# A change to a kernel

A Trainium2 kernel in raw Bass. Each change is traced through the code before it is run; then its result is given, and at the end why.

## The inputs

From the reference program:

~~~python
kernel_name = 'mk_metaformer_d1_conv_nchw512_r4_dc0041'
~~~

The reference program's inputs, by name, type and shape:

~~~text
x: float32 [16, 128, 28, 28]
L0_conv_dw_w: float32 [128, 1, 3, 3]
L0_conv_dw_b: float32 [128]
L0_conv_bn1_g: float32 [128]
L0_conv_bn1_b: float32 [128]
L0_conv_bn1_m: float32 [128]
L0_conv_bn1_v: float32 [128]
L0_conv_pw_w: float32 [128, 128, 1, 1]
L0_conv_pw_b: float32 [128]
L0_conv_bn2_g: float32 [128]
L0_conv_bn2_b: float32 [128]
L0_conv_bn2_m: float32 [128]
L0_conv_bn2_v: float32 [128]
L0_ffn_Wr: float32 [128, 8]
L0_ffn_W1: float32 [8, 128, 512]
L0_ffn_b1: float32 [8, 512]
L0_ffn_W2: float32 [8, 512, 128]
L0_ffn_b2: float32 [8, 128]
~~~

## The kernel

This version passes the check below. Parts that the changes do not touch are left out, as marked.

~~~python
from contextlib import ExitStack
import concourse.bass as bass
from concourse import mybir
ALU = mybir.AluOpType
ACT = mybir.ActivationFunctionType
AX_X = mybir.AxisListType.X
F32 = mybir.dt.float32
F16 = mybir.dt.float16
I32 = mybir.dt.int32
U32 = mybir.dt.uint32
ds = bass.ds
B, C, H, W = 16, 128, 28, 28
HW = H * W
P = 112
TPI = HW // P
TILES = B * TPI
N = B * HW
E, F, CAP = 8, 512, 1024
SB = CAP // 128
FT = F // 128
ROW = C + E
HALF = HW // 2
LINES = H // 2
PW = W + 2
HS = CAP // 2
# ... lines 26 to 28 left out
PE_TAPS = 4
TAPS = [(dy, dx) for dy in range(3) for dx in range(3)]
DVE_TAPS = len(TAPS) - PE_TAPS
# ... lines 32 to 36 left out
BUFS = 4
ENDS = 4
def steps(eng, step):
    for pair in range(LOOP_FIRST):
# ... lines 41 to 45 left out
    for pair in range(LOOP_END, LAST_PAIR):
        for u in range(2):
            step(pair, u)
def image(pair, u, lag):
    o = u - lag
    img, use = pair * 2 + o, pair + o // 2
    active = not isinstance(pair, int) or 0 <= img < B
    return active, img, o % 2, use
def since(number, first):
    return not isinstance(number, int) or number >= first
def build(nc, x, dw_w, dw_b, bn1_g, bn1_b, bn1_m, bn1_v, pw_w, pw_b, bn2_g, bn2_b, bn2_m, bn2_v,
# ... lines 57 to 61 left out
    with ExitStack() as ctx:
        def sb(name, shape, dt=F32):
            return ctx.enter_context(nc.sbuf_tensor(name, shape, dt))
        def sem(name):
            return ctx.enter_context(nc.semaphore(name))
# ... lines 67 to 72 left out
        psA, psB, psC, psD = (ctx.enter_context(nc.psum_tensor(f"ps{n}", [128, 2, 512], F32)) for n in "ABCD")
# ... lines 74 to 76 left out
        before = sb("before", [P, P])
# ... lines 78 to 85 left out
        eps_c = sb("eps_c", [128, 1])
        eps_t = sb("eps_t", [128, 1])
        warm = sb("warm", [128, 1])
        zero_rows = sb("zero_rows", [P, TPI * C])
        prm = sb("prm", [128, 10])
        fold = sb("fold", [128, 12])
# ... lines 92 to 96 left out
        wr_raw = sb("wr_raw", [128, E])
        wr_c = sb("wr_c", [128, E])
        b1_raw = sb("b1_raw", [E * FT, 128])
        b1_T = sb("b1_T", [128, E * FT])
        b2_raw = sb("b2_raw", [E, 128])
        b2_T = sb("b2_T", [128, E])
        x_in = sb("x_in", [128, 2, HW])
# ... lines 104 to 113 stand in the diff
        limits = sb("limits", [128, 2])
        keep1 = sb("keep1", [128, 2])
        keep2 = sb("keep2", [128, 2])
        x1 = sb("x1", [128, 2, HW])
        x1_all = sb("x1_all", [128, N])
        rows = sb("rows", [P, 2, TPI * ROW])
        logits = sb("logits", [P, TILES * E])
        dist = sb("dist", [128, HW])
        junk = conv[:, :, :].rearrange("c q n -> c (q n)").bitcast(mybir.dt.bfloat16).rearrange("c (k n) -> c k n", n=HW)
        exps = sb("exps", [128, HW])
# ... lines 124 to 127 left out
        odd_dist = sb("odd_dist", [128, HW], I32)
        signs = sb("signs", [128, HW], mybir.dt.bfloat16)
# ... lines 130 to 159 left out
        picked_in = [picked[:, 0, :, :], picked[:, 1, :, :]] + [
            spare[:, :, :].rearrange("s q n -> s (q n)")[:, 0:SB * ROW].rearrange("s (b r) -> s b r", r=ROW)
            for spare in (x_in, x_res)]
# ... lines 163 to 167 left out
        y_rows = sb("y_rows", [128, 2, SB, C])
        y_in = [ln_tok[:, 0, :], ln_tok[:, 1, :], x_pad[0:P, 0, 0:TPI * C], x_pad[0:P, 1, 0:TPI * C]]
        o_img = [act2[:, 0:1, :], act2[:, 1:2, :], act1[:, 0:1, :], act1[:, 1:2, :]]
        end_regions = (psB, psD, psA, psC)
        x_pad_v = x_pad[:, :, :].rearrange("c q (h w) -> c q h w", w=PW)
        ln_tiles = psA[0:P, :, :].rearrange("p a (t c) -> p (a t) c", c=C)
        row_tiles = psD[0:P, :, :].rearrange("p a (t c) -> p (a t) c", c=C)
        def ln_region(img):
            return row_tiles if isinstance(img, int) and img in (1, 3) else ln_tiles
        last_tiles = psC[0:P, :, :].rearrange("p a (t c) -> p (a t) c", c=C)
        def row_region(img):
            if isinstance(img, int) and img == B - 1:
                return last_tiles
            return ln_tiles if isinstance(img, int) and img == B - 3 else row_tiles
        hidden_bank = [psB[:, 0, :], psB[:, 1, :], psC[:, 0, :], psC[:, 1, :]]
        def logit_region(img):
            return row_region(img)[:, TPI, 0:TPI * E].rearrange("p (t e) -> p t e", e=E)
        s_ident, s_avg = sem("ident_ready"), sem("avg_ready")
        s_prm, s_w = sem("params_loaded"), sem("weights_loaded")
        s_cz, s_const = sem("eps_ready"), sem("consts_ready")
# ... lines 188 to 202 stand in the diff
            "search_turned", "search_math", "exps_summed", "candidates", "counted", "totals", "rounds"))
        s_ltt, s_ltc = sem("logits_turned"), sem("logits_T_ready")
        s_tie1, s_pm, s_own, s_g, s_idx = (sem(n) for n in (
            "ties_before", "slot_math", "tile_ranks_ready", "slot_ranks", "slots_found"))
        s_gat = [[sem(f"rows_gathered_h{h}_{k}") for k in range(BUFS)] for h in range(2)]
        s_sca = pair_of("rows_scattered")
        s_w1, s_w2 = pair_of("w1_loaded"), pair_of("w2_loaded")
        s_pt, s_ptc, s_l1, s_gelu, s_l2, s_yb, s_bt, s_yr = (sem(n) for n in (
            "picked_turned", "picked_T_ready", "hidden_sums", "hidden_ready", "out_sums", "out_biased", "out_turned", "out_rows"))
# ... lines 212 to 219 stand in the diff
        block = ctx.enter_context(nc.Block())
        PM = 10
        @block.sync
        def _(sp):
            def load_x(img, q):
                sp.dma_start(x_in[:, q:q + 1, :], x_d[:, ds(img, 1), :]).then_inc(s_xin[q], 16)
            load_x(0, 0)
# ... lines 227 to 237 stand in the diff
                    if since(img, 2):
                        sp.wait_ge(s_x1, img - 1)
                    sp.dma_start(x_res[:, q:q + 1, :], x_d[:, ds(img, 1), :]).then_inc(s_xres[q], 16)
                    if isinstance(img, int) and img == 0:
                        sp.wait_ge(s_const, 1)
                    sp.dma_start(y_t[:, ds(img, 1), :, :].rearrange("p i t c -> p (i t) c"),
                                 zero_rows[:, :].rearrange("p (t c) -> p t c", c=C)).then_inc(s_yz, 16)
                on, img, q, use = image(pair, u, 5)
                if on:
                    sp.wait_ge(s_rl, img + 1)
                    sp.wait_ge(s_n3, img + 1)
                    sp.dma_start(rows_t[:, ds(img, 1), :, :].rearrange("p i t c -> p (i t) c"),
                                 rows[:, q, :].rearrange("p (t c) -> p t c", c=ROW)).then_inc(s_rows[q], 16)
                on, img, q, use = image(pair, u, 3)
                if on:
                    sp.wait_ge(s_x1, img + 1)
                    sp.dma_start(x1_all[:, ds(img * HW, HW)], x1[:, q, :]).then_inc(s_x1c[q], 16)
            steps(sp, step)
            def load_w(e, q):
                sp.dma_start(w1[:, q:q + 1, :], w1_d[:, ds(e, 1), :]).then_inc(s_w1[q], 16)
                sp.dma_start(w2[:, q, :].rearrange("p (t d) -> p t d", d=C),
                             w2_d[:, ds(e, 1), :, :].rearrange("p e t d -> p (e t) d")).then_inc(s_w2[q], 16)
            for q in range(2):
                load_w(q, q)
            for e in range(2, E):
                sp.wait_ge(s_l2, (e - 1) * 2)
                load_w(e, e % 2)
            sp.wait_ge(s_sca[0], 16 * SB * E // 2)
# ... lines 266 to 280 left out
        def _(pool):
# ... lines 282 to 332 left out
            for q in range(2):
                pool.wait_ge(s_rows[q], 16 * B // 2)
# ... lines 335 to 354 left out
            scatter(7)
        @block.scalar
        def _(act):
            act.dma_start(pw_raw[:, :], pw_w.rearrange("o c h w -> o (c h w)")).then_inc(s_w, 16)
            act.dma_start(wr_raw[:, :], Wr).then_inc(s_w, 16)
            act.dma_start(b1_raw[:, :], b1.rearrange("e (t f) -> (e t) f", f=128)).then_inc(s_w, 16)
# ... lines 361 to 373 stand in the diff
                        ins = nc.scalar.activation(rows[:, q5, t * ROW:t * ROW + C], row_region(img5)[:, t, :], ACT.Identity,
                                                   bias=row_sm[:, 6, t:t + 1], scale=row_sm[:, 5, t:t + 1])
                    ins.then_inc(s_n3, 1)
                def second_activation():
                    if since(img3, 2):
                        act.wait_ge(s_x1, img3 - 1)
                    for h in range(2):
                        act.wait_ge(s_pw, img3 * 2 + h + 1)
                        nc.scalar.activation(act2[:, q3, h * HALF:(h + 1) * HALF], psB[:, h, 0:HALF], ACT.Relu,
                                             bias=fold[:, 9:10], scale=fold[:, 5:6]).then_inc(s_h2, 1)
                    if since(img3, 1):
                        act.wait_ge(s_kp2, img3)
                    if on2 and since(img2, 1):
                        act.wait_ge(s_sg1, img2)
                    act.wait_ge(s_h2, img3 * 2 + 2)
                    nc.scalar.activation(signs[:, :], act2[:, q3, :], ACT.Sign, bias=limits[:, 1:2],
                                         accum_out=keep2[:, 0:1]).then_inc(s_sg2, 1)
                def first_signs():
                    if since(img2, 1):
                        act.wait_ge(s_kp1, img2)
                    if on3:
                        act.wait_ge(s_sg2, img3 + 1)
                    act.wait_ge(s_h1, img2 + 1)
                    nc.scalar.activation(signs[:, :], act1[:, q2, :], ACT.Sign, bias=limits[:, 0:1],
                                         accum_out=keep1[:, 0:1]).then_inc(s_sg1, 1)
                def first_activation():
                    if isinstance(img2, int) and img2 == 0:
                        act.wait_ge(s_setup, 1)
                    act.wait_ge(s_tap, img2 + 1)
                    if since(img2, 2):
                        act.wait_ge(s_pw, img2 * 2 - 2)
                    nc.scalar.activation(act1[:, q2, :], conv[:, q2, :], ACT.Relu,
                                         bias=fold[:, 8:9], scale=fold[:, 4:5]).then_inc(s_h1, 1)
                ending = not image(pair, u, 1)[0]
                if ending and on3:
                    second_activation()
                if ending and on2:
                    first_activation()
# ... lines 412 to 430 stand in the diff
                        for t in tiles:
                            ins = nc.scalar.activation(ln_tok[:, q, t * C:(t + 1) * C], ln_region(img)[:, t, :], ACT.Identity,
                                                       bias=ln_sm[:, 6, t:t + 1], scale=ln_sm[:, 5, t:t + 1])
                        ins.then_inc(s_n1, 1)
                    if isinstance(img, int) and img == 0:
                        act.wait_ge(s_wps, 1)
# ... lines 437 to 449 stand in the diff
                    if since(img, 2):
                        act.wait_ge(s_tap, img - 1)
                        act.wait_ge(s_conv, img * 2 - 2)
                    for a, (lo, n) in enumerate(((0, 16), (16, 12))):
# ... lines 454 to 459 stand in the diff
            def count_signs(r, last=False):
                act.wait_ge(s_cand, r + 1)
                for column, lo in ((3, 0),) if last else ((3, 0), (2, HALF)):
                    value = 0 if last else column
                    ins = nc.scalar.activation(signs[:, lo:HW] if column == 3 else signs2[:, :], odd_dist[:, lo:HW].bitcast(F32),
                                               ACT.Sign, bias=cand[:, value:value + 1].bitcast(F32), scale=-1.0,
                                               accum_out=sign_sum[:, column:column + 1])
                ins.then_inc(s_sgn, 1)
# ... lines 468 to 471 left out
            nc.scalar.activation(warm[:, :], eps_c[:, :], ACT.Exp)
            act.wait_ge(s_odd, 1)
            for k in range(UNROLL):
# ... lines 475 to 477 left out
                if k == 2:
                    act.wait_ge(s_sd, 3)
                    nc.scalar.activation(exps[:, :], dist[:, :], ACT.Exp, scale=-1.0, accum_out=zsum[:, :]).then_inc(s_se, 1)
# ... lines 481 to 497 left out
            def gelus(e, h, some=range(FT)):
                for f in some:
                    act.wait_ge(s_l1, e * (2 * FT) + (h * FT + f + 1))
                    act.sem_inc(s_act, 1)
                    nc.scalar.activation(hid[:, f, h * HS:(h + 1) * HS], hidden_bank[f], ACT.Gelu,
                                         bias=b1_T[:, ds(e * FT + f, 1)]).then_inc(s_gelu, 1)
# ... lines 504 to 532 left out
            with act.Fori(0, B // ENDS) as turn:
                for k in range(ENDS):
                    act.wait_ge(s_fa, turn * ENDS + k + 1)
                    act.dma_start(out_d[:, ds(turn * ENDS + k, 1), :], o_img[k]).then_inc(s_fo[k], 16)
        @block.tensor
        def _(pe):
            pe.wait_ge(s_ident, 1)
            def turn_weights():
                pe.wait_ge(s_avg, 1)
                pe.wait_ge(s_w, 64)
                nc.tensor.transpose(psB[:, 0, 0:128], pw_raw[:, :], ident[:, :])
                nc.tensor.transpose(psB[:, 0, 128:128 + E * FT], b1_raw[:, :], ident[0:E * FT, 0:E * FT])
                nc.tensor.transpose(psB[:, 0, 256:256 + E], b2_raw[:, :], ident[0:E, 0:E])
                nc.tensor.matmul(psB[:, 0, 384:384 + E], avg[:, :], wr_raw[:, :], start=True, stop=True).then_inc(s_wps, 1)
            def conv_half(img, q, h):
                if since(img, 1):
                    pe.wait_ge(s_taken, img * 2 + h - 1)
                for n in range(PE_TAPS):
                    dy, dx = TAPS[n]
                    y0 = h * LINES + dy
                    ins = nc.tensor.matmul(psC[:, h, 0:HALF].rearrange("c (h w) -> c h w", w=W), tap_diag[:, n, :],
                                           x_pad_v[:, q, y0:y0 + LINES, dx:dx + W],
                                           start=(n == 0), stop=(n == PE_TAPS - 1))
                ins.then_inc(s_conv, 1)
            def turn_x(img, q, use):
                pe.wait_ge(s_xin[q], use * 16 + 16)
                for a, tiles in enumerate(BANK_TILES):
                    if isinstance(img, int) and img in (2, 3):
                        pe.wait_ge(s_n1, img * 2 + a - 3)
                    elif since(img, 4):
                        pe.wait_ge(s_n1, img * 2 + a - 1)
# ... lines 564 to 580 stand in the diff
                    if isinstance(img1, int) and img1 == 0:
                        pe.wait_ge(s_setup, 1)
                    pe.wait_ge(s_pad, img1 * 2 + 1)
                    conv_half(img1, q1, 0)
                if on3:
                    pe.wait_ge(s_wm, img3 + 1)
                    if on1:
                        pe.wait_ge(s_pad, img1 * 2 + 2)
                    else:
                        pe.wait_ge(s_h2, img3 * 2)
# ... lines 591 to 593 left out
                on, img, q, use = image(pair, u, 4)
                if on:
                    if isinstance(img, int) and img == B - 3:
                        pe.wait_ge(s_n1, B * 2)
                    elif isinstance(img, int) and img == B - 1:
                        pe.wait_ge(s_taken, B * 2)
                    elif isinstance(img, int) and img == 0:
                        pe.wait_ge(s_n1, 8)
                    elif since(img, 1):
                        before_it = img - 1 if isinstance(img, int) and img > B - 3 else img
                        pe.wait_ge(s_n3, before_it)
                        pe.wait_ge(s_rl, before_it)
                    pe.wait_ge(s_x1, img + 1)
                    for t in range(TPI):
                        ins = nc.tensor.transpose(row_region(img)[:, t, :], x1[:, q, t * P:(t + 1) * P], ident[:, :])
                        if t == BANK_TILES[0][-1]:
                            ins.then_inc(s_t3, 1)
                    for t in range(TPI):
# ... lines 612 to 617 stand in the diff
                on, img, q, use = image(pair, u, 0)
                if on:
                    if on3:
                        pe.wait_ge(s_h2, img3 * 2 + 2)
                    elif since(img, 1):
                        pe.wait_ge(s_pad, img * 2)
                    else:
                        pe.wait_ge(s_setup, 1)
                    for a, tiles in enumerate(BANK_TILES):
                        pe.wait_ge(s_n1, img * 2 + a + 1)
                        for t in tiles:
                            ins = nc.tensor.transpose(psB[:, a, (t % 4) * P:(t % 4 + 1) * P],
                                                      ln_tok[:, q, t * C:(t + 1) * C], ident[0:P, 0:P])
                        ins.then_inc(s_t2, 1)
            steps(pe, step)
            pe.wait_ge(s_n3, B - 2)
            pe.wait_ge(s_rl, B)
            pe.wait_ge(s_h2, 2 * B)
            by_tile = logits[:, :].rearrange("p (t k) -> p t k", t=TPI)
            for t in range(TPI):
                ins = nc.tensor.transpose(psA[:, t // 4, (t % 4) * P:(t % 4 + 1) * P], by_tile[:, t, :], ident[0:P, 0:P])
            ins.then_inc(s_sp, 1)
# ... lines 640 to 643 left out
            pe.wait_ge(s_n3, B - 1)
            by_expert = logits[:, :].rearrange("p (k e) -> p e k", e=E)
            for a in range(2):
                for e in range(4 * a, 4 * a + 4):
                    ins = nc.tensor.transpose(psD[0:P, a, (e % 4) * P:(e % 4 + 1) * P], by_expert[:, e, :], ident[0:P, 0:P])
# ... lines 649 to 671 left out
            def slot_ranks(e):
                for b in range(SB):
                    if b % 4 == 0:
                        pe.wait_ge(s_own, e * 2 + (b // 4 + 1))
                    ins = nc.tensor.matmul(psD[:, b // 4, (b % 4) * 128:(b % 4) * 128 + P + 1], s_in[:, b * 128:(b + 1) * 128],
# ... lines 677 to 679 left out
            def turn_picked(e, h):
# ... lines 681 to 685 left out
                for b in range(4):
                    ins = nc.tensor.transpose(psA[:, h, b * 128:(b + 1) * 128], picked_in[e % BUFS][:, h * 4 + b, 0:C], ident[:, :])
# ... lines 688 to 708 left out
            def down(e, q, h):
                first = isinstance(e, int) and e == 0 and h == 0
                pe.wait_ge(s_gelu, FT if first else e * (2 * FT) + (FT + 3 + h))
                for f in range(FT):
                    ins = nc.tensor.matmul((psA if first else psC)[:, h, :], w2[:, q, f * C:(f + 1) * C], hid[:, f, h * HS:(h + 1) * HS],
                                           start=(f == 0), stop=(f == FT - 1))
                ins.then_inc(s_l2, 1)
            def back(e, h, another):
# ... lines 717 to 719 left out
                for b in range(4):
                    if b % 2 == 0:
                        pe.wait_ge(s_yb, 2 if first else e * 4 + (2 * h + b // 2 + 1))
                    ins = nc.tensor.transpose(psA[:, h, b * 128:(b + 1) * 128], y_T[:, h * HS + b * 128:h * HS + (b + 1) * 128], ident[:, :])
# ... lines 724 to 775 left out
            def turn_back(img, k, turn):
                pe.wait_ge(s_yl[k], turn * 16 + 16)
                if since(img, ENDS):
                    pe.wait_ge(s_fa, img - (ENDS - 1))
                for t in range(TPI):
                    ins = nc.tensor.transpose(end_regions[k][:, t // 4, (t % 4) * P:(t % 4 + 1) * P],
                                              y_in[k][:, t * C:(t + 1) * C], ident[0:P, 0:P])
                ins.then_inc(s_ft, 1)
            for k in range(ENDS):
                turn_back(k, k, 0)
            with pe.Fori(1, B // ENDS) as turn:
                for k in range(ENDS):
# ... lines 788 to 817 stand in the diff
                y0, lines = (h * LINES, LINES) if first else (0, H)
                o = conv[:, q, y0 * W:(y0 + lines) * W].rearrange("c (h w) -> c h w", w=W)
                acc = psC[:, h, 0:HALF].rearrange("c (h w) -> c h w", w=W) if first else o
                return nc.vector.scalar_tensor_tensor(o, x_pad_v[:, q, y0 + dy:y0 + dy + lines, dx:dx + W],
                                                      taps_w[:, PE_TAPS + n:PE_TAPS + n + 1], acc, ALU.mult, ALU.add)
            def first_tap(img, q, h):
                dve.wait_ge(s_conv, img * 2 + h + 1)
                if since(img, 2):
                    dve.wait_ge(s_h1, img - 1)
                tap(q, 0, h, True).then_inc(s_taken, 1)
            def later_tap(img, q, n):
                if n == 1:
                    dve.wait_ge(s_taken, img * 2 + 2)
                else:
                    dve.wait_ge(s_tapn, img * (DVE_TAPS - 2) + n - 1)
                tap(q, n, 0, False).then_inc(s_tapn if n < DVE_TAPS - 1 else s_tap, 1)
            pv = prm[:, 0:8].rearrange("c (n k) -> c k n", k=4)
            def setup_first():
                dve.wait_ge(s_prm, 16 * 11)
                nc.vector.tensor_scalar(fold[:, 0:2], pv[:, 3, :], BN_EPS, None, ALU.add).then_inc(s_bnv, 1)
                nc.vector.tensor_tensor(fold[:, 6:8], prm[:, 8:10], pv[:, 2, :], ALU.subtract).then_inc(s_tiny, 1)
            def setup_rest():
                dve.wait_ge(s_bns, 1)
                nc.vector.reciprocal(fold[:, 10:12], fold[:, 2:4]).then_inc(s_tiny, 1)
                dve.wait_ge(s_tiny, 2)
                nc.vector.tensor_tensor(fold[:, 4:6], fold[:, 10:12], pv[:, 0, :], ALU.mult).then_inc(s_tiny, 1)
                dve.wait_ge(s_tiny, 3)
                nc.vector.tensor_tensor(fold[:, 8:10], fold[:, 6:8], fold[:, 4:6], ALU.mult).then_inc(s_tiny, 1)
                dve.wait_ge(s_tiny, 4)
                nc.vector.tensor_tensor(fold[:, 8:10], fold[:, 8:10], pv[:, 1, :], ALU.add)
                dve.wait_ge(s_const, 1)
                for n in range(PE_TAPS):
                    nc.vector.tensor_scalar(tap_diag[:, n, :], ident[:, :], taps_w[:, n:n + 1], None, ALU.mult)
                nc.vector.tensor_scalar(mod_i[:, :], mod_i[:, :], E - 1, None, ALU.bitwise_and).then_inc(s_tiny, 1)
                nc.vector.tensor_scalar(cand[:, :], round_bits[:, :], 29, None, ALU.logical_shift_left).then_inc(s_cand, 1)
                nc.vector.tensor_scalar(round_bits[:, :], round_bits[:, :], 27, None, ALU.logical_shift_left).then_inc(s_bits, 1)
                nc.vector.tensor_scalar(part_i[:, 1:2], part_i[:, 0:1], B - 1, None, ALU.bitwise_and)
                nc.vector.tensor_scalar(part_i[:, 2:3], part_i[:, 0:1], 4, None, ALU.logical_shift_right).then_inc(s_tiny, 1)
                dve.wait_ge(s_tiny, 6)
                nc.vector.scalar_tensor_tensor(tile_col[:, :], part_i[:, 1:2], float(TPI), part_i[:, 2:3], ALU.mult, ALU.add)\
                    .then_inc(s_tiny, 1)
                dve.wait_ge(s_tiny, 7)
                nc.vector.tensor_scalar(before[:, :], tile_row[:, :], tile_col[:, :], None, ALU.is_gt)
                nc.vector.tensor_copy(s_abs[:, P:P + 1], tile_col[:, :])
                nc.vector.tensor_scalar(same_expert[:, :], mod_i[:, :], 0, None, ALU.is_equal)
                nc.vector.tensor_scalar(same16[:, :], mod_i[:, :], 0, None, ALU.is_equal)
                nc.vector.tensor_scalar(half_same[:, :], mod_i[:, :], 0, 0.5, ALU.is_equal, ALU.mult)
                dve.wait_ge(s_wps, 1)
                dve.wait_ge(s_wsb, 1)
                nc.vector.tensor_tensor(wr_c[:, :], wr_raw[:, :], psB[:, 0, 384:384 + E], ALU.subtract).then_inc(s_setup, 1)
            def step(pair, u):
                on0, img0, q0, _ = image(pair, u, 0)
                on1, img1, q1, _ = image(pair, u, 1)
                on2, img2, q2, _ = image(pair, u, 2)
                on3, img3, q3, use3 = image(pair, u, 3)
                on4, img4, q4, _ = image(pair, u, 4)
                on5, img5, q5, use5 = image(pair, u, 5)
                def keep_first():
                    dve.wait_ge(s_sg1, img3 + 1)
                    nc.vector.tensor_scalar(keep1[:, 1:2], keep1[:, 0:1], 0.5 - HW, None, ALU.is_gt).then_inc(s_kp1, 1)
                def mask_weights():
                    dve.wait_ge(s_kp1, img3 + 1)
                    if since(img3, 2):
                        dve.wait_ge(s_pw, img3 * 2 - 2)
# ... lines 882 to 899 stand in the diff
                    if since(img5, 2):
# ... lines 901 to 955 stand in the diff
            dve.wait_ge(s_sp, 1)
            nc.vector.reduce_max(bmax[:, 0:1], la, AX_X)
            nc.vector.reduce_max(bmax[:, 1:2], lb, AX_X).then_inc(s_sdi, 1)
            dve.wait_ge(s_sdi, 1)
            nc.vector.tensor_tensor(bmax[:, 0:1], bmax[:, 0:1], bmax[:, 1:2], ALU.max).then_inc(s_sd, 1)
            dve.wait_ge(s_sp, 2)
            nc.vector.tensor_reduce(mrow[:, 1, 0:E], psB[0:1, 0, 0:128].rearrange("a (i e) -> a e i", e=E), AX_X, ALU.max)\
                .then_inc(s_sdi, 1)
            dve.wait_ge(s_sdi, 2)
            nc.vector.tensor_copy(mrow[:, 2, :].rearrange("a (i e) -> a i e", e=E),
                                  mrow[:, 1, 0:E].unsqueeze(1).to_broadcast([1, B, E])).then_inc(s_sd, 1)
            dve.wait_ge(s_sp, 3)
            nc.vector.tensor_copy(mcol[:, :], psB[:, 0, 128:129]).then_inc(s_sdi, 1)
            dve.wait_ge(s_sdi, 3)
            nc.vector.tensor_scalar(dist[:, 0:4 * P], la, mcol[:, :], -1.0, ALU.subtract, ALU.mult)
            nc.vector.tensor_scalar(dist[:, 4 * P:HW], lb, mcol[:, :], -1.0, ALU.subtract, ALU.mult).then_inc(s_sd, 1)
            dve.wait_ge(s_sd, 3)
            nc.vector.tensor_scalar(odd_dist[:, :], dist[:, :].bitcast(I32), 1, None, ALU.bitwise_or).then_inc(s_odd, 1)
            def count(column, value, n, offset):
                return nc.vector.tensor_scalar(junk[:, column, 0:n], dist[:, 0:n], value.bitcast(F32), -offset, ALU.is_lt, ALU.add,
                                               accum_out=cnt[:, column:column + 1])
            sums = psA[:, 0, 0:4]
            def search_round(r):
                dve.wait_ge(s_cand, r + 1)
                count(1, cand[:, 1:2], HW, OFFSET)
# ... lines 981 to 1062 left out
            def bias_out(e, h):
# ... lines 1064 to 1067 left out
                for part in range(2):
                    lo = part * HS // 2
# ... lines 1070 to 1109 left out
            def add_up(img, k, turn):
# ... lines 1111 to 1113 left out
                for a, (lo, n) in enumerate(((0, 4 * P), (4 * P, 3 * P))):
                    ins = nc.vector.tensor_tensor(o_img[k][:, 0, lo:lo + n], end_regions[k][:, a, 0:n],
# ... lines 1116 to 1144 left out
~~~

## The check

Each version is built for the chip and then run in the instruction-level simulator with its race detector on. The run must end, and the outputs must be finite and agree with the reference within bounds. A version can fail by a data race, a semaphore race, a deadlock, NaN or inf, wrong values, a read of memory that it has not written, or a refusal by the build. The simulator fills memory that was never written with NaN and refuses most reads of bytes that still belong to an earlier tile.

## Change 1, to the kernel above

~~~diff
--- before.py
+++ after.py
@@ -104,10 +104,9 @@
         x_res = sb("x_res", [128, 2, HW])
         x_pad = sb("x_pad", [128, 2, (H + 2) * PW])
         ln_tok = sb("ln_tok", [P, 2, TPI * C])
-        ln_st = sb("ln_st", [P, TPI, 6])
-        ln_sm = sb("ln_sm", [P, 7, TPI])
-        row_st = sb("row_st", [P, TPI, 6])
-        row_sm = sb("row_sm", [P, 7, TPI])
+        st = sb("st", [P, 2 * TPI, 6])
+        sm = sb("sm", [P, 7, 2 * TPI])
+        ln_sm, row_sm = sm[:, :, 0:TPI], sm[:, :, TPI:2 * TPI]
         conv = sb("conv", [128, 2, HW])
         act1 = sb("act1", [128, 2, HW])
         act2 = sb("act2", [128, 2, HW])
@@ -188,15 +187,15 @@
         s_setup, s_tiny, s_bnv, s_bns, s_wps, s_wsb = (sem(n) for n in (
             "setup_ready", "setup_math", "bn_var", "bn_std", "weights_turned", "weights_ready"))
         s_xin, s_xres = pair_of("x_in_loaded"), pair_of("x_res_loaded")
-        s_t1, s_m1, s_mom1, s_std1, s_sc1, s_n1 = (sem(n) for n in (
-            "ln_tokens", "ln_math", "ln_moments", "ln_std", "ln_scale", "ln_normed"))
+        s_t1, s_m1, s_std1, s_n1 = (sem(n) for n in ("ln_tokens", "ln_stats", "ln_std", "ln_normed"))
+        s_ma, s_mb, s_mom, s_inv, s_sc = (sem(n) for n in ("sums_ready", "squares_ready", "moments", "inverses", "scales"))
         s_t2, s_pad, s_conv, s_taken, s_tap, s_h1, s_sg1, s_kp1, s_wm = (sem(n) for n in (
             "ln_channels", "padded", "conv_sums", "conv_taken", "taps_added", "act1_ready", "act1_signs", "keep1_ready", "pw_masked_ready"))
         s_pw, s_h2, s_sg2, s_kp2, s_x1 = (sem(n) for n in (
             "pw_sums", "act2_ready", "act2_signs", "keep2_ready", "x1_ready"))
         s_x1c = pair_of("x1_kept")
-        s_t3, s_m3, s_mom3, s_std3, s_sc3, s_n3, s_lg, s_rl = (sem(n) for n in (
-            "row_tokens", "row_math", "row_moments", "row_std", "row_scale", "row_normed", "logits_ready", "row_logits"))
+        s_t3, s_m3, s_std3, s_n3, s_rl = (sem(n) for n in (
+            "row_tokens", "row_stats", "row_std", "row_normed", "row_logits"))
         s_rows = pair_of("rows_stored")
         s_yz = sem("y_zeroed")
         s_sp, s_sd, s_se, s_cand, s_cnt, s_tot, s_rnd = (sem(n) for n in (
@@ -212,8 +211,8 @@
         s_ge, s_gt = sem("gate_exp"), sem("gate_ready")
         s_yl, s_fo = ([sem(f"{name}{k}") for k in range(ENDS)] for name in ("y_loaded", "out_stored"))
         s_ft, s_fa = sem("final_turned"), sem("final_added")
-        s_inv1, s_inv3, s_tapn, s_sdi, s_pd, s_odd, s_sgn = (sem(n) for n in (
-            "ln_inverse", "row_inverse", "inner_taps", "search_inner", "slot_count", "odd_dist_ready", "signs_summed"))
+        s_tapn, s_sdi, s_pd, s_odd, s_sgn = (sem(n) for n in (
+            "inner_taps", "search_inner", "slot_count", "odd_dist_ready", "signs_summed"))
         s_bits, s_nest, s_fit, s_end = (sem(n) for n in ("next_bits", "nested_ready", "fitting_ready", "search_end"))
         s_pool, s_act = sem("pool_past_waits"), sem("act_past_waits")
         ctx.enter_context(nc.allow_low_precision(reason="a partition's counts are whole numbers up to HW: fp16 holds them exactly"))
@@ -227,11 +226,11 @@
             for n, src in enumerate((bn1_g, bn1_b, bn1_m, bn1_v, bn2_g, bn2_b, bn2_m, bn2_v, dw_b, pw_b)):
                 sp.dma_start(prm[:, n:n + 1], src.rearrange("(c a) -> c a", a=1)).then_inc(s_prm, 16)
             sp.dma_start(taps_w[:, :], dw_w.rearrange("c a h w -> c (a h w)")).then_inc(s_prm, 16)
+            load_x(1, 1)
             def step(pair, u):
-                on, img, q, use = image(pair, u, -1)
+                on, img, q, use = image(pair, u, -2)
                 if on:
-                    if since(img, 2):
-                        sp.wait_ge(s_t1, img * 2 - 2)
+                    sp.wait_ge(s_t1, img * 2 - 2)
                     load_x(img, q)
                 on, img, q, use = image(pair, u, 2)
                 if on:
@@ -361,13 +360,21 @@
             act.dma_start(b2_raw[:, :], b2).then_inc(s_w, 16)
             act.wait_ge(s_cz, 1)
             nc.scalar.activation(warm[:, :], eps_c[:, :], ACT.Sqrt)
+            def ln_root(img):
+                nc.scalar.activation(ln_sm[:, 4, :], ln_sm[:, 3, :], ACT.Sqrt, bias=eps_c[0:P, :],
+                                     scale=1.0 / C).then_inc(s_std1, 1)
+            act.wait_ge(s_mom, 1)
+            ln_root(0)
+            act.wait_ge(s_bnv, 1)
+            nc.scalar.activation(fold[:, 2:4], fold[:, 0:2], ACT.Sqrt).then_inc(s_bns, 1)
             def step(pair, u):
+                onN, imgN, _, _ = image(pair, u, -1)
                 on2, img2, q2, _ = image(pair, u, 2)
                 on3, img3, q3, _ = image(pair, u, 3)
                 on5, img5, q5, use5 = image(pair, u, 5)
                 on, img, q, use = image(pair, u, 0)
                 def norm_rows():
-                    act.wait_ge(s_sc3, img5 + 1)
+                    act.wait_ge(s_sc, img5 + 6)
                     if since(img5, 2):
                         act.wait_ge(s_rows[q5], use5 * 16)
                     for t in range(TPI):
@@ -412,19 +419,10 @@
                     first_signs()
                 if on5:
                     norm_rows()
-                if on:
-                    if isinstance(img, int) and img == 0:
-                        act.wait_ge(s_cz, 1)
-                    act.wait_ge(s_mom1, img + 1)
-                    nc.scalar.activation(ln_sm[:, 4, :], ln_sm[:, 3, :], ACT.Sqrt, bias=eps_c[0:P, :],
-                                         scale=1.0 / C).then_inc(s_std1, 1)
-                    if isinstance(img, int) and img == 0:
-                        act.wait_ge(s_bnv, 1)
-                        nc.scalar.activation(fold[:, 2:4], fold[:, 0:2], ACT.Sqrt).then_inc(s_bns, 1)
-                if on3 and not ending:
+                if on3 and not on and not ending:
                     second_activation()
                 if on:
-                    act.wait_ge(s_sc1, img + 1)
+                    act.wait_ge(s_sc, img + 1)
                     if since(img, 2):
                         act.wait_ge(s_t2, img * 2 - 2)
                     for tiles in BANK_TILES:
@@ -437,13 +435,21 @@
                         nc.scalar.activation(pw_T[:, :], psB[:, 0, 0:128], ACT.Copy)
                         nc.scalar.activation(b1_T[:, :], psB[:, 0, 128:128 + E * FT], ACT.Copy)
                         nc.scalar.activation(b2_T[:, :], psB[:, 0, 256:256 + E], ACT.Copy).then_inc(s_wsb, 1)
+                if on3 and on:
+                    second_activation()
                 if on2 and not ending:
                     first_activation()
                 on4, img4, _, _ = image(pair, u, 4)
+                def roots():
+                    if onN:
+                        act.wait_ge(s_mom, imgN + 1)
+                        ln_root(imgN)
+                    if on4:
+                        act.wait_ge(s_mom, img4 + 6)
+                        nc.scalar.activation(row_sm[:, 4, :], row_sm[:, 3, :], ACT.Sqrt, bias=eps_t[0:P, :],
+                                             scale=1.0 / C).then_inc(s_std3, 1)
                 if on4:
-                    act.wait_ge(s_mom3, img4 + 1)
-                    nc.scalar.activation(row_sm[:, 4, :], row_sm[:, 3, :], ACT.Sqrt, bias=eps_t[0:P, :],
-                                         scale=1.0 / C).then_inc(s_std3, 1)
+                    roots()
                 if on:
                     if isinstance(img, int) and img == 0:
                         act.wait_ge(s_const, 1)
@@ -454,6 +460,8 @@
                         act.wait_ge(s_t2, img * 2 + a + 1)
                         nc.scalar.activation(x_pad_v[:, q, 1 + lo:1 + lo + n, 1:1 + W],
                                              psB[:, a, 0:n * W].rearrange("c (h w) -> c h w", w=W), ACT.Copy).then_inc(s_pad, 1)
+                if onN and not on4:
+                    roots()
                 if on2 and not ending:
                     first_signs()
             steps(act, step)
@@ -564,17 +572,13 @@
                     for t in tiles:
                         ins = nc.tensor.transpose(ln_region(img)[:, t, :], x_in[:, q, t * P:(t + 1) * P], ident[:, :])
                     ins.then_inc(s_t1, 1)
+            turn_x(0, 0, 0)
+            turn_weights()
             def step(pair, u):
-                on, img, q, use = image(pair, u, 0)
-                if on:
-                    if isinstance(img, int) and img < 4:
-                        if img == 0:
-                            turn_x(0, 0, 0)
-                            turn_weights()
-                        if img < 3:
-                            turn_x(img + 1, 1 - q, use + q)
-                    else:
-                        turn_x(img, q, use)
+                onN, imgN, qN, useN = image(pair, u, -1)
+                filling = isinstance(imgN, int) and imgN < 4
+                if filling:
+                    turn_x(imgN, qN, useN)
                 on1, img1, q1, use1 = image(pair, u, 1)
                 on3, img3, q, use = image(pair, u, 3)
                 if on1:
@@ -612,6 +616,8 @@
                         ins = nc.tensor.matmul(logit_region(img)[:, t, :], x1[:, q, t * P:(t + 1) * P], wr_c[:, :],
                                                start=True, stop=True)
                     ins.then_inc(s_t3, 1)
+                if onN and not filling:
+                    turn_x(imgN, qN, useN)
                 if on1:
                     pe.wait_ge(s_pad, img1 * 2 + 2)
                     conv_half(img1, q1, 1)
@@ -788,30 +794,38 @@
                     turn_back(turn * ENDS + k, k, turn)
         @block.vector
         def _(dve):
-            def stats(region, st, s_math, img, s_turned):
+            def stats(region, lo, s_math, img, s_turned):
                 for a, tiles in enumerate(BANK_TILES):
                     dve.wait_ge(s_turned, img * 2 + a + 1)
                     for t in tiles:
-                        ins = nc.vector.bn_stats(st[:, t, :], region[:, t, :])
+                        ins = nc.vector.bn_stats(st[:, lo + t, :], region[:, t, :])
                 ins.then_inc(s_math, 1)
-            def moments_a(st, sm, s_math, img):
-                dve.wait_ge(s_math, img * 3 + 1)
-                nc.vector.tensor_tensor(sm[:, 1, :], st[:, :, 1], st[:, :, 4], ALU.subtract)
-                nc.vector.tensor_tensor(sm[:, 2, :], st[:, :, 2], st[:, :, 5], ALU.add)
-                nc.vector.tensor_tensor(sm[:, 0, :], st[:, :, 1], st[:, :, 4], ALU.add).then_inc(s_math, 1)
-            def moments_b(sm, s_math, img):
-                dve.wait_ge(s_math, img * 3 + 2)
-                nc.vector.scalar_tensor_tensor(sm[:, 1, :], sm[:, 1, :], C / 4.0, sm[:, 1, :], ALU.mult, ALU.mult)\
-                    .then_inc(s_math, 1)
-            def moments_c(sm, s_math, s_mom, img):
-                dve.wait_ge(s_math, img * 3 + 3)
-                nc.vector.tensor_tensor(sm[:, 3, :], sm[:, 1, :], sm[:, 2, :], ALU.add).then_inc(s_mom, 1)
-            def inverse(sm, s_std, s_inv, img):
-                dve.wait_ge(s_std, img + 1)
-                nc.vector.reciprocal(sm[:, 5, :], sm[:, 4, :]).then_inc(s_inv, 1)
-            def shift(sm, s_inv, s_sc, img):
-                dve.wait_ge(s_inv, img + 1)
-                nc.vector.scalar_tensor_tensor(sm[:, 6, :], sm[:, 0, :], -0.5, sm[:, 5, :], ALU.mult, ALU.mult)\
+            def columns(on_ln, on_row):
+                return slice(0 if on_ln else TPI, 2 * TPI if on_row else TPI)
+            def moments_a(ln, row, cols):
+                if ln is not None:
+                    dve.wait_ge(s_m1, ln + 1)
+                if row is not None:
+                    dve.wait_ge(s_m3, row + 1)
+                nc.vector.tensor_tensor(sm[:, 1, cols], st[:, cols, 1], st[:, cols, 4], ALU.subtract)
+                nc.vector.tensor_tensor(sm[:, 2, cols], st[:, cols, 2], st[:, cols, 5], ALU.add)
+                nc.vector.tensor_tensor(sm[:, 0, cols], st[:, cols, 1], st[:, cols, 4], ALU.add).then_inc(s_ma, 1)
+            def moments_b(number, cols):
+                dve.wait_ge(s_ma, number + 1)
+                nc.vector.scalar_tensor_tensor(sm[:, 1, cols], sm[:, 1, cols], C / 4.0, sm[:, 1, cols], ALU.mult, ALU.mult)\
+                    .then_inc(s_mb, 1)
+            def moments_c(number, cols):
+                dve.wait_ge(s_mb, number + 1)
+                nc.vector.tensor_tensor(sm[:, 3, cols], sm[:, 1, cols], sm[:, 2, cols], ALU.add).then_inc(s_mom, 1)
+            def inverse(ln, row, cols):
+                if ln is not None:
+                    dve.wait_ge(s_std1, ln + 1)
+                if row is not None:
+                    dve.wait_ge(s_std3, row + 1)
+                nc.vector.reciprocal(sm[:, 5, cols], sm[:, 4, cols]).then_inc(s_inv, 1)
+            def shift(number, cols):
+                dve.wait_ge(s_inv, number + 1)
+                nc.vector.scalar_tensor_tensor(sm[:, 6, cols], sm[:, 0, cols], -0.5, sm[:, 5, cols], ALU.mult, ALU.mult)\
                     .then_inc(s_sc, 1)
             def tap(q, n, h, first):
                 dy, dx = TAPS[PE_TAPS + n]
@@ -882,18 +896,31 @@
                     if isinstance(img3, int) and img3 == 0:
                         dve.wait_ge(s_wsb, 1)
                     nc.vector.tensor_scalar(pw_masked[:, q3, :], pw_T[:, :], keep1[:, 1:2], None, ALU.mult).then_inc(s_wm, 1)
-                if on0:
-                    stats(ln_region(img0), ln_st, s_m1, img0, s_t1)
+                onN, imgN, _, _ = image(pair, u, -1)
+                now = columns(on0, on5)
+                now_ln, now_row = img0 if on0 else None, img5 if on5 else None
+                new = columns(onN, on4)
+                new_ln, new_row = imgN if onN else None, img4 if on4 else None
+                def keep_second():
+                    dve.wait_ge(s_sg2, img3 + 1)
+                    nc.vector.tensor_scalar(keep2[:, 1:2], keep2[:, 0:1], 0.5 - HW, None, ALU.is_gt).then_inc(s_kp2, 1)
+                def residual_sum():
+                    dve.wait_ge(s_kp2, img3 + 1)
+                    dve.wait_ge(s_xres[q3], use3 * 16 + 16)
+                    if since(img3, 2):
+                        dve.wait_ge(s_t3, img3 * 2 - 2)
+                        dve.wait_ge(s_x1c[q3], use3 * 16)
+                    nc.vector.scalar_tensor_tensor(x1[:, q3, :], act2[:, q3, :], keep2[:, 1:2], x_res[:, q3, :],
+                                                   ALU.mult, ALU.add).then_inc(s_x1, 1)
                 if on3 and not on1:
                     if on2:
                         later_tap(img2, q2, 1)
                     keep_first()
                     mask_weights()
+                if on0 or on5:
+                    inverse(now_ln, now_row, now)
                 if on5:
-                    if since(img5, 1):
-                        dve.wait_ge(s_n3, img5)
-                    inverse(row_sm, s_std3, s_inv3, img5)
-                    dve.wait_ge(s_inv3, img5 + 1)
+                    dve.wait_ge(s_inv, img0 + 1)
                     inv = row_sm[:, 5, :].unsqueeze(2).to_broadcast([P, TPI, E])
                     lg = logits[:, :].rearrange("p (t k) -> p t k", t=TPI)[:, :, ds(img5 * E, E)]
                     nc.vector.tensor_tensor(lg, logit_region(img5), inv, ALU.mult)
@@ -901,55 +928,53 @@
                         dve.wait_ge(s_rows[q5], use5 * 16)
                     nc.vector.tensor_tensor(rows[:, q5, :].rearrange("p (t c) -> p t c", c=ROW)[:, :, C:ROW],
                                             logit_region(img5), inv, ALU.mult).then_inc(s_rl, 1)
+                    dve.wait_ge(s_rl, img5 + 1)
+                if on0 or on5:
+                    shift(img0, now)
+                if on0 and isinstance(img0, int) and img0 == 0:
+                    setup_rest()
+                if on2 and (on1 or not on3):
+                    later_tap(img2, q2, 1)
                 if on3 and on1:
                     keep_first()
-                if on5:
-                    dve.wait_ge(s_rl, img5 + 1)
-                    shift(row_sm, s_inv3, s_sc3, img5)
-                if on2 and (on1 or not on3):
-                    later_tap(img2, q2, 1)
-                if on0:
-                    moments_a(ln_st, ln_sm, s_m1, img0)
                 if on3 and on1:
                     mask_weights()
-                if on0:
-                    moments_b(ln_sm, s_m1, img0)
-                if on2 and DVE_TAPS > 2:
+                if on2:
                     later_tap(img2, q2, 2)
-                if on0:
-                    moments_c(ln_sm, s_m1, s_mom1, img0)
-                    if isinstance(img0, int) and img0 == 0:
-                        setup_first()
-                if on2 and DVE_TAPS > 3:
                     later_tap(img2, q2, 3)
-                if on0:
-                    inverse(ln_sm, s_std1, s_inv1, img0)
-                if on2 and DVE_TAPS > 4:
+                if onN and on4:
+                    stats(row_region(img4), TPI, s_m3, img4, s_t3)
+                if on2:
                     later_tap(img2, q2, 4)
-                if on0:
-                    shift(ln_sm, s_inv1, s_sc1, img0)
-                    if isinstance(img0, int) and img0 == 0:
-                        setup_rest()
+                if onN:
+                    stats(ln_region(imgN), 0, s_m1, imgN, s_t1)
+                    moments_a(new_ln, new_row, new)
+                    if not on1:
+                        moments_b(img0 + 1, new)
+                        moments_c(img0 + 1, new)
                 if on1:
                     first_tap(img1, q1, 0)
+                    if onN:
+                        moments_b(img0 + 1, new)
                 if on3:
-                    dve.wait_ge(s_sg2, img3 + 1)
-                    nc.vector.tensor_scalar(keep2[:, 1:2], keep2[:, 0:1], 0.5 - HW, None, ALU.is_gt).then_inc(s_kp2, 1)
-                    dve.wait_ge(s_kp2, img3 + 1)
-                    dve.wait_ge(s_xres[q3], use3 * 16 + 16)
-                    if since(img3, 2):
-                        dve.wait_ge(s_t3, img3 * 2 - 2)
-                        dve.wait_ge(s_x1c[q3], use3 * 16)
-                    nc.vector.scalar_tensor_tensor(x1[:, q3, :], act2[:, q3, :], keep2[:, 1:2], x_res[:, q3, :],
-                                                   ALU.mult, ALU.add).then_inc(s_x1, 1)
-                if on4:
-                    stats(row_region(img4), row_st, s_m3, img4, s_t3)
-                    moments_a(row_st, row_sm, s_m3, img4)
+                    keep_second()
+                if onN and on1:
+                    moments_c(img0 + 1, new)
+                if on3:
+                    residual_sum()
+                if on4 and not onN:
+                    stats(row_region(img4), TPI, s_m3, img4, s_t3)
+                    moments_a(None, img4, new)
                 if on1:
                     first_tap(img1, q1, 1)
-                if on4:
-                    moments_b(row_sm, s_m3, img4)
-                    moments_c(row_sm, s_m3, s_mom3, img4)
+                if on4 and not onN:
+                    moments_b(img0 + 1, new)
+                    moments_c(img0 + 1, new)
+            stats(ln_region(0), 0, s_m1, 0, s_t1)
+            moments_a(0, None, columns(True, False))
+            moments_b(0, columns(True, False))
+            moments_c(0, columns(True, False))
+            setup_first()
             steps(dve, step)
             la = psA[:, 0, 0:4 * P]
             lb = psA[:, 1, 0:3 * P]
~~~

### Trace

1. Hunks in order.
   - `ln_st/row_st` become `st` (14 columns) and `ln_sm/row_sm` become halves of `sm`.
   - Semaphores `s_mom1/s_sc1/s_mom3/s_sc3/s_lg/s_inv1/s_inv3` go; `s_ma, s_mb, s_mom, s_inv, s_sc` come.
   - SP: `load_x(1, 1)` moves ahead of the loop and the loop loads at lag -2.
   - ACT: the first root and the BN root become a prologue, `norm_rows` waits on `s_sc`, `second_activation` moves behind the norm, and `roots()` joins the next image's root with the row root.
   - PE: `turn_x(0)` and `turn_weights` become a prologue, and the next image is turned one step early.
   - DVE: the moments for image k+1 and rows of image k-4 share one set of instructions. The inverse and shift for k and k-5 are shared too. The `s_n3` wait goes.

2. Space and names. `sm` is 7*14*4 = 392 bytes per partition, the sum of the old two; `st` likewise matches. Seven semaphores leave and five come. `ln_sm` and `row_sm` remain as views, with P = 112 partitions starting at 0. Operands remain SBUF or PSUM reads on DVE and ACT, with strided columns.

3. Do the shared counters count steps evenly? Let k be img0. `inverse` and `shift` run `if on0 or on5`: on0 for k = 0..15, on5 for k = 5..20, so every k = 0..20. `shift` waits `s_inv, img0 + 1`; ACT waits `s_sc, img + 1` and `s_sc, img5 + 6`, both k+1. At k=0 this is 1, at k=9 it is 10, at k=20 it is 21.
   Moments run number 0 in the prologue, then onN for k = 0..14 and `on4 and not onN` for k = 15..19. Number k+1 is hit once each. `roots` waits `imgN + 1` and `img4 + 6`, both k+2. The counts agree.

4. Do the column slices cover initialised data? At k=0..4 `now` is 0:7. At k=4 `new` is 0:14, with ln image 5 and row image 0 both put through `stats` before `moments_a`, which waits on both `s_m1` and `s_m3`. At k=5..15 `now` is 0:14, with roots of both taken at k-1. At k=15 `new` is 7:14, and k=16..20 uses 7:14 only. No unwritten column is read.

5. Same-engine read-after-write on DVE, which the Trainium skill's VectorE page says the drain does not make safe. `moments_a` to `moments_b` goes through `s_ma`, b to c through `s_mb`, inverse to shift and to the logits through `s_inv`. `bn_stats` to `moments_a` goes through `s_m1/s_m3`. Row 0 of `sm`, read by the next step's shift, was covered by the `s_ma` wait. `keep2` goes through `s_kp2`. All closed.

6. With `dve.wait_ge(s_n3, img5)` gone, can the inverse overwrite `sm[:, 5]` or the shift `sm[:, 6]` while ACT reads them? ACT at step k-1 runs `norm_rows`, then the ln norm, then `roots()`. The inverse at step k waits `s_std1, ln + 1` and `s_std3, row + 1`, both incremented by roots behind those norms. The Trainium skill's PSUM page calls the ScalarE queue strict FIFO, and the increment fires on completion, so the norms are finished. For k=16 to 20 only the row root exists, still behind `norm_rows`.
   Row 3: `moments_c` at step k follows the inverse that waited for the previous roots. Row 4: roots at step k wait for `s_mom`, whose instruction is behind the inverse that read row 4. Ordered.

7. Load and turn of x. In SP step k, image k+2 waits `s_t1 >= 2k+2`, meaning images 0..k turned, so `x_in[q]` is free; at k=0 that is `s_t1 >= 2`. Lag -2 gives q = u. PE at step k waits `useN * 16 + 16`: for image 2 (pair 0, u=1) o=2, q=0, use=1, wait 32, the second load in slot 0. Image 1 has use 0, wait 16, served by the early `load_x(1, 1)`.
   In the rolled loop `active` is always true, so the largest pair must keep 2*pair+3 <= 15, pair <= 6. The old lag -1 needed 2*pair+2 <= 15, also pair <= 6. The constants are left out, but the condition is the same.

8. PSUM. Image 2 to psA waits `s_n1 >= 1, 2`; image 3 to psD waits 3, 4; image 4 waits 7, 8, given by image 3's norm at ACT step 3. Later images wait for the same half of k. So a bank is rewritten only after ACT and DVE left it, and DVE reads half 0 of k+1 at most beside ACT on half 1, a different bank.
   Rows in psD: image 0 waits `s_n1 >= 8`; later ones wait `s_n3` and `s_rl`. Could DVE read the logits in psD bank 1 while `norm_rows` reads bank 1? `dve.wait_ge(s_rl, img5 + 1)` stands before `shift`, and ACT waits on `s_sc`, so no collision. Image 13 in psA waits `s_n1 >= 32`; image 15 in psC waits `s_taken`.

9. Prologue deadlock? PE turns image 0; DVE does statistics, moments (`s_mom` = 1), then `setup_first`; ACT roots, waits `s_bnv`, makes `s_bns`. In step 0 DVE does the inverse and `shift` before `setup_rest`, whose wait on `s_wsb` needs ACT's norm of image 0, which needs `s_sc` = 1. That is already given. `s_wps` comes from the PE prologue. PE's psB transposes wait `s_setup`. It proceeds.

10. A middle step, k=9. DVE: inverse, logits, shift, taps 1, mask, taps 2 and 3, then row statistics of image 5, which need PE rows. PE before that: conv half 0, `s_wm` (mask already issued), pw sums, then `s_n3 >= 5` and `s_rl >= 5`, from ACT and DVE early in step 9. PE then turns image 10, waiting on ACT's norm of 9, which needs `s_sc`.
    ACT next does `second_activation` (`s_pw`, available), then `first_activation`, which needs tap 4, behind the row statistics PE already supplied. Then `roots` needs `moments_c`, behind `first_tap` half 0 (conv half 0 issued first) and `keep_second` (`s_sg2`, already behind ACT). Pad copies follow; nothing before them in DVE's step waits on pad of image 9. No cycle.

11. The fill and the end. At k=3, not on4, pad copies precede roots; they need `s_t2`, and PE needs `s_h2 >= 2`, from `second_activation` earlier on ACT. PE's turn of image 4 needs its load and norm 3. At k=15 `on3 and on` places `second_activation` after the norm. At k=16 the `not on and not ending` branch takes it. At k=17 ACT starts with it; DVE runs tap 1, `keep_first` and `mask_weights` first, so `s_pw` comes. Each step calls it once, and `first_signs` follows it. At k=16 moments b and c follow `first_tap` half 1, whose conv half 1 needs only earlier padding and `s_taken`. It drains.

12. Weighing. No fault was met in the counts, columns, banks or waiting order. The riskiest new access is the shared write of `sm[:, 5, cols]` and `sm[:, 6, cols]` without the old `s_n3` wait; `dve.wait_ge(s_std3, row + 1)` with ACT's program order closes it. Left-out lines could still use a removed name. The forecast is that the version runs to the end with correct values.

Verdict before the run: it passes the check (chance of passing: 86 in 100).

### Result

The version passed the check. It also gave the right result on a Trainium2 chip.

## Why change 1 passed

A near version failed with a data race:

~~~text
PsumBankConflict: PSUM bank conflict (core 0): DVE READ(psD) and the earlier Activation READ(psD) both use PSUM bank 7, partitions 0-31, and nothing orders them: the earlier instruction is Activation instruction #80 and engine DVE is only synchronized with Activation instructions through #73.
Prior Instruction I-944 : ACT Activation out=[dt.float32@rows_set+816:[[1904, 112], [1, 128]]] in=[dt.float32@psD_set+768:[[1024, 112], [1, 128]], dt.float32@sm_set+97:[[98, 112], [1, 1]], dt.float32@sm_set+83:[[98, 112], [1, 1]], 0] func=ActivationFunctionType.Identity  update:S[row_normed]++1
[cut]
~~~

From that version to this one:

~~~diff
--- before.py
+++ after.py
@@ -925,4 +925,9 @@
                     lg = logits[:, :].rearrange("p (t k) -> p t k", t=TPI)[:, :, ds(img5 * E, E)]
                     nc.vector.tensor_tensor(lg, logit_region(img5), inv, ALU.mult)
+                    if since(img5, 2):
+                        dve.wait_ge(s_rows[q5], use5 * 16)
+                    nc.vector.tensor_tensor(rows[:, q5, :].rearrange("p (t c) -> p t c", c=ROW)[:, :, C:ROW],
+                                            logit_region(img5), inv, ALU.mult).then_inc(s_rl, 1)
+                    dve.wait_ge(s_rl, img5 + 1)
                 if on0 or on5:
                     shift(img0, now)
@@ -933,9 +938,4 @@
                 if on3 and on1:
                     keep_first()
-                if on5:
-                    if since(img5, 2):
-                        dve.wait_ge(s_rows[q5], use5 * 16)
-                    nc.vector.tensor_tensor(rows[:, q5, :].rearrange("p (t c) -> p t c", c=ROW)[:, :, C:ROW],
-                                            logit_region(img5), inv, ALU.mult).then_inc(s_rl, 1)
                 if on3 and on1:
                     mask_weights()
~~~

The riskiest place is PSUM bank sharing between the row logits and the row normalisation. `logit_region` is tile `TPI` of the row region, so in psD it lies in the second bank, with token tiles 4 to 6. `norm_rows` on ACT reads those tiles once `act.wait_ge(s_sc, img5 + 6)` passes, and `shift` gives that increment. In the passing version both DVE reads of the logits come first. The second increments `s_rl`, and `dve.wait_ge(s_rl, img5 + 1)` stands before `shift(img0, now)`.

The near version calls `shift` after the first logit multiply and leaves the multiply into `rows` for after `keep_first()`. ACT is then released while a DVE read is outstanding. The ACT instruction named reads `psD_set+768`, tile 6, and writes `rows_set+816`, which is 6 × 136. It updates `row_normed`, so it ends a `norm_rows`. The printed part of the message does not name the DVE instruction, but its counts fit the moved multiply. That multiply follows `keep_first()`, whose `s_sg1` wait orders DVE only behind the `first_signs` that ACT issues just before this `norm_rows`; #74 to #80 are then the seven tiles of that `norm_rows`.

The deciding rule stands in the Trainium skill's PSUM page and in the message: two engines on one bank and quadrant must be ordered, two reads included.

The removed `s_n3` wait is replaced by `dve.wait_ge(s_std3, row + 1)`: that root follows the previous `norm_rows` on ACT's FIFO queue.

The trace in hindsight. The forecast was right. Step 8 decided it: it asked whether DVE could read the logits in psD bank 1 beside `norm_rows` and closed that with the `s_rl` wait before `shift`, which is the order the near version breaks. Step 6 closed the other half, the dropped `s_n3` wait. Step 7 rested on left-out loop constants, and step 12 left open a removed name in hidden lines; the passing run settles both for this version, and the chip run gave the right result too.

To carry over. When a shared semaphore releases another engine onto a PSUM bank, check that every read of that bank by the releasing engine is complete before the increment, or is ordered behind the released engine's reads by another wait, reads against reads included. Do this for each instruction moved across the increment.
